# A change to a kernel

A Trainium2 kernel in raw Bass. Each change is traced through the code before it is run; then its result is given, and at the end why.

## The inputs

From the reference program:

~~~python
kernel_name = 'mk_vit_tower_d1_tok_img2048_r4_cd74d9'
~~~

The reference program's inputs, by name, type and shape:

~~~text
x: float32 [16, 256, 64, 2]
L0_tok_log_dt: float32 [256]
L0_tok_B_ri: float32 [256, 64, 2]
L0_tok_inv_A_real: float32 [256, 64]
L0_tok_A_imag: float32 [256, 64]
L0_attn_w_qkv: float32 [512, 1536]
L0_attn_b_qkv: float32 [1536]
L0_attn_pool_q: float32 [4, 512]
L0_attn_w_lm_qkv: float32 [512, 1536]
L0_attn_b_lm_qkv: float32 [1536]
L0_attn_w_lm_out: float32 [512, 512]
L0_attn_b_lm_out: float32 [512]
L0_attn_w_l2t_q: float32 [512, 512]
L0_attn_b_l2t_q: float32 [512]
L0_attn_w_l2t_out: float32 [512, 512]
L0_attn_b_l2t_out: float32 [512]
L0_attn_w_lm_kv: float32 [512, 1024]
L0_attn_b_lm_kv: float32 [1024]
L0_attn_w_out: float32 [512, 512]
L0_attn_b_out: float32 [512]
L0_attn_w_gate: float32 [512, 32]
L0_attn_b_gate: float32 [32]
L0_ffn_w_gate: float32 [2048, 512]
L0_ffn_w_up: float32 [2048, 512]
L0_ffn_w_down: float32 [512, 2048]
~~~

## The kernel

This version passes the check below. Parts that the changes do not touch are left out, as marked.

~~~python
import math
from contextlib import ExitStack, contextmanager
import concourse.bass as bass
import numpy as np
from concourse import mybir
ALU = mybir.AluOpType
ACT = mybir.ActivationFunctionType
AX = mybir.AxisListType
F32 = mybir.dt.float32
BF16 = mybir.dt.bfloat16
FP8 = mybir.dt.float8e4
U32 = mybir.dt.uint32
P = 128
BATCH = 16
TOK = 256
D = 512
NST = 64
H = 32
DH = 16
M = 4
S = 64
NBLK = TOK // S
NL = NBLK * M
ROWS = BATCH * NL
I = 2048
KC = D // P
# ... lines 27 to 29 left out
SCALE = DH ** -0.5
# ... lines 31 to 69 left out
    def __init__(self, eng, sem, per=0, turn=None):
        self.eng, self.sem, self.per, self.turn, self.n = eng, sem, per, turn, 0
# ... lines 72 to 82 left out
    def __init__(self, sem, per=1):
        self.sem, self.per = sem, per
# ... lines 85 to 90 left out
def tokenizer(nc, A, K, consts_d, h_d):
    CH = 16
    CS = 13
    NCH = TOK // CH
    ctx = ExitStack()
    with ctx:
        def sb(name, shape, dt=F32):
            return ctx.enter_context(nc.sbuf_tensor(name, shape, dt))
        def sem(name):
            return nc.alloc_semaphore(name)
# ... lines 101 to 112 left out
        W = sb("tk_w", [P, 2, TOK, 8])
# ... lines 114 to 118 left out
        R, hs = (W[:, k].rearrange("p t b -> p (t b)").rearrange("p (u t a) -> p u t a", u=2, t=CH)
                 for k in range(2))
        ps = [ctx.enter_context(nc.psum_tensor(f"tk_ps{i}", [P, 512], F32)) for i in range(8)]
# ... lines 122 to 153 left out
        block = ctx.enter_context(nc.Block())
        @block.sync
        def _(sp):
            sp.dma_start(cst[:], consts_d).then_inc(s_ld, 16)
            sp.dma_start(ldt[:], A["L0_tok_log_dt"].rearrange("(a p) -> p a", p=P)).then_inc(s_ld, 16)
            sp.dma_start(iar[:], A["L0_tok_inv_A_real"].rearrange("(a p) n -> p a n", p=P)).then_inc(s_ld, 16)
            sp.dma_start(aim[:], A["L0_tok_A_imag"].rearrange("(a p) n -> p a n", p=P)).then_inc(s_ld, 16)
            sp.dma_start(bri[:], A["L0_tok_B_ri"].rearrange("(a p) n r -> p a n r", p=P)).then_inc(s_ld, 16)
# ... lines 162 to 165 left out
            sp.dma_start(K.bias_rows[:, 0:gate0], bias[0:gate0].partition_broadcast(P)).then_inc(K.s_bias, 16)
            sp.dma_start(K.bias_rows[:, gate0 + H:], bias[gate0:].partition_broadcast(P)).then_inc(K.s_bias, 16)
# ... lines 168 to 176 left out
        def _(act):
# ... lines 178 to 239 left out
        def _(dve):
# ... lines 241 to 345 left out
            for ch in range(NCH):
# ... lines 347 to 355 left out
                dve.tensor_tensor(L[:, u, 0, 0:CS], L[:, u, 0, 0:CS], L[:, u, 1, 0:CS], ALU.add).then_inc(l_ready, 1)
                dve.wait_ge(sin_ready, ch + 1)
                dve.wait_ge(s_er, ch // 2 + 1)
                dve.tensor_tensor(R[:, u], nf[:, u], ER[:, t0:t0 + CH], ALU.mult).then_inc(r_ready, 1)
# ... lines 360 to 362 left out
        def _(pe):
# ... lines 364 to 397 left out
class PoolAttention:
    def __init__(self, nc, ctx, name):
        def sb(n, shape, dt=F32):
            return ctx.enter_context(nc.sbuf_tensor(f"{name}_{n}", shape, dt))
        def count(n, per=1):
            return PerTile(nc.alloc_semaphore(f"{name}_{n}"), per)
# ... lines 404 to 409 left out
        self.zeroed = nc.alloc_semaphore(f"{name}_zeroed")
        self.scores = count("scores")
# ... lines 412 to 418 left out
        self.lm = count("lm")
# ... lines 420 to 425 left out
    def vector_max(self, dve, t, bank):
        dve.wait_ge(self.scores.sem, self.scores.upto(t))
# ... lines 428 to 440 left out
    def tensor_transpose(self, pe, t, bank, ident):
        pe.wait_ge(self.prob.sem, self.prob.upto(t))
        pe.transpose(bank[:, P:2 * P], self.pa[:].rearrange("p b s -> p (b s)"), ident).then_inc(self.ptp.sem, 1)
# ... lines 444 to 455 left out
    def vector_pick(self, dve, t, bank, headm, out):
        dve.wait_ge(self.sums.sem, self.sums.upto(t))
        dve.wait_ge(self.lm.sem, self.lm.done(t, 1))
# ... lines 459 to 464 left out
        ins.then_inc(self.lm.sem, 1)
def attention_local(nc, A, K, h_s, q_s, k_s, v_s, o_s):
    ctx = ExitStack()
    with ctx:
        def sb(name, shape, dt=F32):
            return ctx.enter_context(nc.sbuf_tensor("al_" + name, shape, dt))
        def sem(name):
            return nc.alloc_semaphore("al_" + name)
# ... lines 473 to 479 left out
        bias_rows = K.bias_rows
# ... lines 481 to 491 left out
        xn = sb("xn", [P, 2, D])
# ... lines 493 to 512 left out
        ps = ctx.enter_context(nc.psum_tensor("al_ps", [P, 8, 512], F32))
        s_w = sem("s_w")
# ... lines 515 to 531 left out
        s_bits = sem("bits")
# ... lines 533 to 552 left out
        block = ctx.enter_context(nc.Block())
        @block.sync
        def _(sp):
            for q in (*hx_in, *v_out, *qk_out, *o_out):
                q.credit(sp)
            for T in range(2):
                sp.dma_start(hx[:, T], h_s[T * P:(T + 1) * P, 0]).then_inc(hx_in[T].sem, 16)
            wv = A["L0_attn_w_qkv"].rearrange("(c p) n -> p c n", p=P)
            sp.dma_start(w[:, :, 2 * D:gate0], wv[:, :, 2 * D:gate0]).then_inc(s_w, 16)
            sp.dma_start(w[:, :, gate0 + H:], wv[:, :, gate0:]).then_inc(s_w, 16)
            sp.dma_start(w[:, :, gate0:gate0 + H], A["L0_attn_w_gate"].rearrange("(c p) n -> p c n", p=P)
                         ).then_inc(s_w, 16)
# ... lines 565 to 574 left out
            def weights(n):
                sp.wait_ge(wv_r.sem, wv_r.done(n, 1))
                for u, x in enumerate(weight_sources(n)):
                    sp.dma_start(qwt[:, u], x).then_inc(wq_in.sem, 16)
            weights(0)
            for n in (1, 2):
                for T in range(2):
                    sp.wait_ge(xn_r.sem, xn_r.upto((n - 1) * 2 + T))
                    sp.dma_start(hx[:, T], h_s[T * P:(T + 1) * P, n]).then_inc(hx_in[T].sem, 16)
            def element(i, last=False):
                for T in range(2):
                    t = i * 2 + T
                    row = lambda x: x[bass.ds(t, 1)].rearrange("a p d -> (a p) d")
                    if last and T == 1:
                        sp.wait_ge(q_p.sem, q_p.upto(t))
                        bias = A["L0_attn_b_lm_qkv"]
                        sp.dma_start(K.weights(0, 3 * D), A["L0_attn_w_lm_qkv"].rearrange("(c p) n -> p c n", p=P)
                                     ).then_inc(K.s_lm, 16)
                        sp.dma_start(K.lm_b[:, 0:2 * KC], bias[0:2 * D].rearrange("(c p) -> p c", p=P)
                                     ).then_inc(K.s_lm, 16)
                        sp.dma_start(K.lm_b[:, 2 * KC:], bias[2 * D:].partition_broadcast(P)).then_inc(K.s_lm, 16)
# ... lines 596 to 600 left out
                    sp.dma_start(row(q_s), qT[:, T].rearrange("p c t -> p (c t)")).then_inc(qk_out[T].sem, 16)
# ... lines 602 to 610 left out
                    sp.dma_start(row(o_s), o[:, T]).then_inc(o_out[T].sem, 16)
# ... lines 612 to 624 left out
        def _(pool):
# ... lines 626 to 629 left out
            def rope_sums(t):
                for part, ready, free, out in ((1, kr_r, kT_p, ks_r), (0, qr_r, qT_p, qs_r)):
# ... lines 632 to 634 left out
                    pool.tensor_tensor(qk[:, part * D:(part + 1) * D].rearrange("p (h d) -> p h d", d=DH), r1[:, heads],
                                       r2[:, heads], ALU.add).then_inc(out.sem, 1)
# ... lines 637 to 669 left out
        def _(act):
# ... lines 671 to 675 left out
            def turned(t, T):
# ... lines 677 to 682 left out
            def values(t, i, T):
                act.wait_ge(vg_a.sem, vg_a.upto(t))
                act.wait_ge(v_out[T].sem, v_out[T].done(i, 1))
                act.activation(v[:, T, 0:half], ps[:, 2, 0:half], ACT.Copy)
                act.wait_ge(qr_r.sem, qr_r.done(t, 1))
                act.activation(tg[:], ps[:, 2, half:half + H], ACT.Tanh, scale=0.5).then_inc(tg_r.sem, 1)
                act.wait_ge(vg_b.sem, vg_b.upto(t))
                act.activation(v[:, T, half:], ps[:, 3, 0:half], ACT.Copy).then_inc(vs_r.sem, 1)
# ... lines 691 to 698 left out
            def key_bias():
                act.activation(ps[:, 5], bias_rows[:, D:2 * D], ACT.Copy).then_inc(bk_r.sem, 1)
            def query_bias():
                act.activation(ps[:, 4], bias_rows[:, 0:D], ACT.Copy).then_inc(bq_r.sem, 1)
            def value_bias():
                act.activation(ps[:, 2, 0:half + H], bias_rows[:, 2 * D:gate0 + H], ACT.Copy)
                act.activation(ps[:, 3, 0:half], bias_rows[:, gate0 + H:], ACT.Copy).then_inc(bv_r.sem, 1)
            act.wait_ge(s_bits, 1)
# ... lines 707 to 773 left out
        def _(dve):
# ... lines 775 to 803 left out
            def gates(t, i, T):
                dve.wait_ge(tg_r.sem, tg_r.upto(t))
                dve.wait_ge(o_out[T].sem, o_out[T].done(i, 1))
                dve.tensor_scalar(omg[:, T], tg[:], -0.5, 0.5, ALU.mult, ALU.add)
                dve.tensor_scalar(o[:, T, D:], tg[:], 0.5, 0.5, ALU.mult, ALU.add)
# ... lines 809 to 833 left out
            dve.tensor_scalar(pqs[:], pqs[:], SCALE, None, ALU.mult).then_inc(s_set, 1)
# ... lines 835 to 892 left out
        def _(pe):
# ... lines 894 to 908 left out
            def values(t, T):
                pe.wait_ge(xT_r.sem, xT_r.upto(t))
                pe.wait_ge(bv_r.sem, bv_r.upto(t))
                project(ps[:, 2, 0:half + H], T, slice(2 * D, gate0 + H)).then_inc(vg_a.sem, 1)
                project(ps[:, 3, 0:half], T, slice(gate0 + H, 3 * D + H)).then_inc(vg_b.sem, 1)
            for bank in (2, 3, 5, 4):
                ins = pe.matmul(ps[:, bank], K.identb[:], caus[:].rearrange("p h s -> p (h s)"), start=True, stop=True)
            ins.then_inc(s_bits, 1)
# ... lines 917 to 919 left out
            pe.wait_ge(s_w, 16 * 3)
# ... lines 921 to 927 left out
            def element(i, last=False):
                for T in range(2):
# ... lines 930 to 946 left out
                    ins.then_inc(att.scores.sem, 1)
# ... lines 948 to 955 left out
                    for k in range(KC):
                        for b in range(2):
                            for g in range(4):
                                rows = slice(32 * g, 32 * g + 32)
# ... lines 960 to 993 left out
def landmark_attention(nc, A, K, k_s, v_s):
    ctx = ExitStack()
    with ctx:
        def sb(name, shape, dt=F32):
            return ctx.enter_context(nc.sbuf_tensor("la_" + name, shape, dt))
        def sem(name):
            return nc.alloc_semaphore("la_" + name)
        c = K.c
        ident = c("ident")
        w, wo, wq = K.weights(0, 3 * D), sb("wo", [P, KC, D]), sb("wq", [P, KC, D])
        bqk, bv = K.lm_b[:, 0:2 * KC], K.lm_b[:, 2 * KC:]
        bo, bq = sb("bo", [P, KC]), sb("bq", [P, KC])
# ... lines 1006 to 1016 left out
        ps = ctx.enter_context(nc.psum_tensor("la_ps", [P, 8, 512], F32))
        s_w, s_w2 = K.s_lm, sem("w2_in")
        s_set, s_qk_p, s_qk, s_kbd, s_v_p, s_v = (sem(n) for n in ("set", "qkp", "qkc", "kbdc", "vp", "vc"))
        s_s, s_mx, s_sub, s_exp, s_pt, s_pta, s_pv, s_rd, s_lo = (sem(n) for n in (
            "s", "mxc", "sub", "exp", "pt", "pta", "pv", "rd", "loc"))
        s_lot, s_lotc, s_op, s_lm, s_qp, s_q = (sem(n) for n in ("lot", "lotc", "op", "lm", "qp", "qc"))
        block = ctx.enter_context(nc.Block())
        @block.sync
        def _(sp):
            sp.dma_start(wo[:], A["L0_attn_w_lm_out"].rearrange("(c p) n -> p c n", p=P)).then_inc(s_w2, 16)
            sp.dma_start(bo[:], A["L0_attn_b_lm_out"].rearrange("(c p) -> p c", p=P)).then_inc(s_w2, 16)
            sp.dma_start(wq[:], A["L0_attn_w_l2t_q"].rearrange("(c p) n -> p c n", p=P)).then_inc(s_w2, 16)
            sp.dma_start(bq[:], A["L0_attn_b_l2t_q"].rearrange("(c p) -> p c", p=P)).then_inc(s_w2, 16)
            for i in range(2):
                sp.dma_start(K.lt_k[:, i].rearrange("p t c d -> p t (c d)"),
                             k_s[2 * i:2 * i + 2].rearrange("a p d -> p a d")).then_inc(K.s_lt[i], 16)
                sp.dma_start(K.lt_v[:, i], v_s[2 * i:2 * i + 2].rearrange("a p d -> p a d")).then_inc(K.s_lt[2 + i], 16)
            sp.wait_ge(s_v_p, 2)
            bias = A["L0_attn_b_lm_kv"]
            sp.dma_start(K.weights(0, D), A["L0_attn_w_l2t_out"].rearrange("(c p) n -> p c n", p=P)
                         ).then_inc(K.s_lk, 16)
            sp.dma_start(K.weights(D, 2 * D), A["L0_attn_w_lm_kv"].rearrange("(c p) n -> p c n", p=P)
                         ).then_inc(K.s_lk, 16)
            sp.dma_start(K.lk_b[:, 0:KC], A["L0_attn_b_l2t_out"].rearrange("(c p) -> p c", p=P)).then_inc(K.s_lk, 16)
            sp.dma_start(K.lk_b[:, KC:2 * KC], bias[0:D].rearrange("(c p) -> p c", p=P)).then_inc(K.s_lk, 16)
            sp.dma_start(K.lk_b[:, 2 * KC:], bias[D:].partition_broadcast(P)).then_inc(K.s_lk, 16)
        @block.scalar
        def _(act):
            act.wait_ge(s_w, 48)
            for m in range(2 * KC):
                act.wait_ge(s_qk_p, m + 1)
                act.activation(qkT[:, m], ps[:, m, 0:ROWS], ACT.Identity, bias=bqk[:, m:m + 1]).then_inc(s_qk, 1)
            def exp(n):
                for g in range(4):
                    act.wait_ge(s_sub, 4 * n + g + 1)
                    act.activation(p[:, n % 2, g], p[:, n % 2, g], ACT.Exp).then_inc(s_exp, 1)
            exp(0)
            for n in range(4):
                for g in range(4):
                    act.wait_ge(s_pt, 4 * n + g + 1)
                    act.activation(pT[:, n % 2, g], ps[:, 4 * (n % 2) + g], ACT.Copy).then_inc(s_pta, 1)
                if n < 3:
                    exp(n + 1)
            for R in range(2):
                act.wait_ge(s_lot, R + 1)
                act.activation(loT[:, :, R * P:(R + 1) * P], ps[:, R].rearrange("p (c t) -> p c t", c=KC), ACT.Copy
                               ).then_inc(s_lotc, 1)
        @block.vector
        def _(dve):
            dve.tensor_scalar(kpar[:], c("par"), SCALE, None, ALU.mult).then_inc(s_set, 1)
# ... lines 1067 to 1075 left out
            dve.wait_ge(s_w, 48)
            for R in range(2):
                dve.wait_ge(s_v_p, R + 1)
                dve.tensor_tensor(v[:, R, :, 0:DH], ps[:, R].rearrange("p (h d) -> p h d", d=DH),
                                  bv[:].rearrange("p (h d) -> p h d", d=DH), ALU.add).then_inc(s_v, 1)
# ... lines 1081 to 1093 left out
            def outputs(n):
                R, hf, u = n // 2, n % 2, n % 2
# ... lines 1096 to 1111 left out
            for m in range(KC):
                dve.wait_ge(s_op, m + 1)
                dve.scalar_tensor_tensor(K.lmfT[:, m], ps[:, 4 + m, 0:ROWS], bo[:, m:m + 1], K.lmfT[:, m],
                                         ALU.add, ALU.add).then_inc(s_lm, 1)
            for m in range(KC):
                dve.wait_ge(s_qp, m + 1)
                dve.tensor_scalar(K.l2qT[:, :, m], ps[:, m, 0:ROWS].rearrange("p (i r) -> p i r", r=NL), bq[:, m:m + 1],
                                  SCALE, ALU.add, ALU.mult).then_inc(s_q, 1)
        @block.tensor
        def _(pe):
            pe.wait_ge(s_w, 48)
# ... lines 1123 to 1127 left out
            for R in range(2):
                pe.wait_ge(s_qk, R + 1)
# ... lines 1130 to 1135 left out
            pe.wait_ge(s_v, 2)
            def scores(n):
                R, hf, u = n // 2, n % 2, n % 2
                if n >= 2:
                    pe.wait_ge(s_lo, n - 1)
                for g in range(4):
                    pe.matmul(ps[:, 4 * u + g], K.identb[:], mask[:].rearrange("p a k -> p (a k)"), start=True,
                              stop=False, skip_group_check=True)
                for j in range(2):
                    for g in range(4):
                        rows = slice(32 * g, 32 * g + 32)
                        cc = 2 * hf + j
                        ins = pe.matmul(ps[:, 4 * u + g, j * 256:(j + 1) * 256], qkT[rows, cc, R * P:(R + 1) * P],
                                        kbd[rows, cc, R].rearrange("p r k -> p (r k)"), start=False, stop=True,
                                        skip_group_check=True)
                ins.then_inc(s_s, 1)
# ... lines 1152 to 1155 left out
            for n in range(4):
                R, hf, u = n // 2, n % 2, n % 2
# ... lines 1158 to 1181 left out
            for m in range(KC):
# ... lines 1183 to 1185 left out
                ins.then_inc(s_op, 1)
            pe.wait_ge(s_lm, KC)
# ... lines 1188 to 1192 left out
def landmarks_from_tokens(nc, K, k_s, v_s):
    ctx = ExitStack()
    with ctx:
        def sb(name, shape, dt=F32):
            return ctx.enter_context(nc.sbuf_tensor("lt_" + name, shape, dt))
        def sem(name):
            return nc.alloc_semaphore("lt_" + name)
# ... lines 1200 to 1208 left out
        ps = ctx.enter_context(nc.psum_tensor("lt_ps", [P, 7, 512], F32))
# ... lines 1210 to 1212 left out
        s_k, s_v = K.s_lt[0:2], K.s_lt[2:4]
        s_zero, s_ql, s_sc, s_max, s_exp, s_rec, s_norm, s_tr, s_copy, s_sum, s_lmx, s_pick, s_still = (sem(n) for n in (
            "zero", "ql", "sc", "max", "exp", "rec", "norm", "tr", "copy", "sums", "lmxr", "pick", "still"))
        block = ctx.enter_context(nc.Block())
        @block.sync
        def _(sp):
            for i in range(2, BATCH):
                u = i % 2
                sp.wait_ge(s_sc, i - 1)
                sp.dma_start(kT[:, u].rearrange("p t c d -> p t (c d)"),
                             k_s[2 * i:2 * i + 2].rearrange("a p d -> p a d")).then_inc(s_k[u], 16)
                sp.wait_ge(s_sum, i - 1)
                sp.dma_start(v[:, u], v_s[2 * i:2 * i + 2].rearrange("a p d -> p a d")).then_inc(s_v[u], 16)
        @block.gpsimd
        def _(pool):
            pool.memset(still[:], 0.0).then_inc(s_still, 1)
            pool.memset(pT[:], 0.0).then_inc(s_zero, 1)
        @block.scalar
        def _(act):
# ... lines 1232 to 1257 left out
        def _(dve):
# ... lines 1259 to 1305 left out
        def _(pe):
            def scores(i):
                u = i % 2
                pe.wait_ge(s_k[u], 16 * (i // 2 + 1))
                pe.wait_ge(s_ql, i + 1)
                if i >= 2:
                    pe.wait_ge(s_exp, i - 1)
                for y in range(Y):
                    T, b = y // 2, y % 2
                    for k in range(KC):
                        ins = pe.matmul(scores_b(u)[32 * k:32 * k + 32, y * S:(y + 1) * S],
                                        ql[:, u, k, y], kT[:, u, T, k, b * S:(b + 1) * S],
                                        start=True, stop=True)
                ins.then_inc(s_sc, 1)
# ... lines 1320 to 1328 left out
            def sums(i):
                u = i % 2
                pe.wait_ge(s_v[u], 16 * (i // 2 + 1))
# ... lines 1332 to 1340 left out
            def stream():
                for _ in range(2):
                    pe.matmul(ps[:, 6], K.identb[:], still[:], start=True, stop=True)
            pe.wait_ge(s_still, 1)
            for _ in range(4):
                stream()
            scores(0)
            for i in range(BATCH):
                transposes(i)
                stream()
                if i + 1 < BATCH:
# ... lines 1352 to 1409 stand in the diff
    st(eng.tensor_reduce(ebits.bitcast(F32), x, AX.X, ALU.max, apply_absolute_value=True))
    st(eng.tensor_scalar(ebits, ebits, EXP_MASK, None, ALU.bitwise_and))
    st(eng.tensor_scalar(ebits, ebits, float(lo), float(hi), ALU.max, ALU.min))
    st.mark(eng.tensor_scalar(inv.bitcast(U32), ebits, -1.0, float((254 + inv_offset) << 23), ALU.mult, ALU.add))
    st(eng.tensor_scalar(back, ebits.bitcast(F32), 2.0 ** back_offset, None, ALU.mult))
RSQRT_SEED = 0x5F3759DF
def rsqrt_steps(dve, st, var, ve, y, t):
    st(dve.tensor_scalar(ve, var, EPS_LN, None, ALU.add))
    st(dve.tensor_scalar(t.bitcast(U32), ve.bitcast(U32), 1, None, ALU.logical_shift_right))
    st(dve.tensor_scalar(y.bitcast(U32), t.bitcast(U32), -1.0, float(RSQRT_SEED), ALU.mult, ALU.add))
    for _ in range(3):
        st(dve.tensor_tensor(t, y, y, ALU.mult))
        st(dve.scalar_tensor_tensor(t, t, -0.5, ve, ALU.mult, ALU.mult))
        st(dve.scalar_tensor_tensor(y, t, 1.5, y, ALU.add, ALU.mult))
def attention_global(nc, A, K, ctx, ps, h_s, q_s, o_s, gv_s, h1_s):
    def sb(name, shape, dt=F32):
        return ctx.enter_context(nc.sbuf_tensor("ag_" + name, shape, dt))
    def sem(name):
        return nc.alloc_semaphore("ag_" + name)
# ... lines 1429 to 1435 stand in the diff
    qT, gate, o, h = sb("qT", [P, 2, 2, KC, P]), sb("gate", [P, 2, 2, H]), sb("o", [P, 2, 2, D]), sb("h", [P, 2, 2, D])
    floor = sb("floor", [P, 2 * H])
    mx, sm, sg = sb("mx", [P, 2 * H]), sb("sm", [P, 2 * H]), sb("sg", [P, 2 * H])
    p, pT = sb("p", [P, 2, D]), sb("pT", [P, 2, KC, P])
# ... lines 1440 to 1443 left out
    xn, xv = sb("xn", [P, 2, D]), sb("xv", [P, 2, D])
# ... lines 1445 to 1447 left out
    s_w, s_b, s_set, s_d, s_pl, s_bits, bias_r = (sem(n) for n in ("w_in", "b_in", "set", "d", "pl", "bits", "bias"))
    q_in, o_in, h_in, g_in, gv_in = ([sem(f"{n}{u}") for u in range(2)] for n in (
        "q_in", "o_in", "h_in", "g_in", "gv_in"))
    h1_out = sem("h1_out")
    mask_r, eb_r = sem("mask"), sem("eb_r")
    gbk_r, gbd_r, s_p, sub_r, exp_r, sg_r, pt_p, pt_r, pv_p, a2_r, a_r, at_p, at_r = (sem(n) for n in (
# ... lines 1454 to 1460 stand in the diff
        return x[2 * i:2 * i + 2].rearrange("a p d -> p a d")
    def sync(sp):
        def queries(i):
            if i >= 2:
# ... lines 1465 to 1470 stand in the diff
                sp.dma_start(gvr[r * NL:(r + 1) * NL, i % 2], gv_s[i * NL:(i + 1) * NL]).then_inc(gv_in[i % 2], 16)
        def gates(i):
            if i >= 2:
                sp.wait_ge(sg_r, i - 1)
            sp.dma_start(gate[:, i % 2], rows_of(o_s, i)[:, :, D:]).then_inc(g_in[i % 2], 16)
        def local(i):
            if i >= 2:
                sp.wait_ge(a_r, i - 1)
            sp.dma_start(o[:, i % 2], rows_of(o_s, i)[:, :, 0:D]).then_inc(o_in[i % 2], 16)
        def residual(i):
            if i >= 2:
                sp.wait_ge(h1_t, 2 * i - 2)
            sp.dma_start(h[:, i % 2], h_s[:, i].rearrange("(b p) d -> p b d", p=P)).then_inc(h_in[i % 2], 16)
        def store(i):
            sp.wait_ge(h1_t, 2 * i + 2)
            sp.dma_start(rows_of(h1_s, i), h1[:]).then_inc(h1_out, 16)
        def quantized(i):
            sp.wait_ge(xq_r, i + 1)
            for T in range(2):
# ... lines 1490 to 1504 stand in the diff
            if 2 <= j + 3 < BATCH:
                local(j + 3)
            if some(j - 2):
                quantized(j - 2)
            if 2 <= j + 4 < BATCH:
                gates(j + 4)
            if some(j):
                store(j)
            if 2 <= j + 2 < BATCH:
                residual(j + 2)
            if 2 <= j + 5 < BATCH:
                queries(j + 5)
            if 2 <= j + 5 < BATCH:
                values(j + 5)
        quantized(BATCH - 2)
        return quantized
    def gpsimd(pool):
        def scaled(i):
            pool.wait_ge(ex_r, i + 1)
            pool.tensor_tensor(xv[:].rearrange("p t (k s) -> p (t k) s", s=QB),
                               xn[:].rearrange("p t (k s) -> p (t k) s", s=QB),
                               inv[:, :, None].to_broadcast([P, 32, QB]), ALU.mult).then_inc(xv_r, 1)
        def gated_sum(i):
# ... lines 1528 to 1531 left out
            pool.tensor_tensor(a[:], a2[:], o[:, i % 2], ALU.add).then_inc(a_r, 1)
        ps_ = Steps(pool, s_pl)
        def deviations(i):
            pool.wait_ge(mv_r, i + 1)
            for _ in range(3):
                ps_(pool.tensor_tensor(t1[:], y[:], y[:], ALU.mult))
                ps_(pool.tensor_tensor(t1[:], t1[:], ve[:], ALU.mult))
                ps_(pool.tensor_scalar(t1[:], t1[:], -0.5, 1.5, ALU.mult, ALU.add))
# ... lines 1540 to 1554 left out
            if some(j - 1):
                scaled(j - 1)
            if some(j):
                deviations(j)
        quantized(BATCH - 2)
# ... lines 1560 to 1566 stand in the diff
                                     scale=c("headm")[:, n:n + 1])
            ins.then_inc(gbk_r, 1)
        def values(i):
            act.wait_ge(gv_in[i % 2], 128 * (i // 2 + 1))
            if i:
                act.wait_ge(pv_p, i)
            rows = gvr[:, i % 2].rearrange("p (c h d) -> p c h d", c=KC, h=8)
            for n in range(8):
                ins = act.activation(gvbd[:, :, n], rows[:, :, n], ACT.Copy, scale=c("headm")[:, n:n + 1])
            ins.then_inc(gbd_r, 1)
# ... lines 1577 to 1584 left out
        def rows(i):
# ... lines 1586 to 1589 left out
        def normalised(i):
# ... lines 1591 to 1593 left out
            for T in range(2):
                ins = act.activation(xn[:, T], h1[:, T], ACT.Identity, bias=nmr[:, T:T + 1], scale=y[:, T:T + 1])
            ins.then_inc(xn_r, 1)
        def bias(i, T):
            if i:
# ... lines 1599 to 1604 stand in the diff
        def masked(i):
            if i:
                act.wait_ge(sub_r, i)
            for T in range(2):
# ... lines 1609 to 1617 stand in the diff
                rows(j + 1)
            if some(j + 2):
                probs(j + 2)
            if some(j + 1):
                bias(j + 1, 0)
# ... lines 1623 to 1629 left out
            if some(j + 4):
                keys(j + 4)
            if 0 < j + 3 < BATCH:
                values(j + 3)
        return normalised
    def vector(dve):
# ... lines 1636 to 1639 left out
        def softmax(i):
            dve.wait_ge(s_p, i + 1)
            s3 = ps[:, 0:2].rearrange("p b (h l) -> p (b h) l", l=NL)
            ls(dve.tensor_reduce(mx[:], s3, AX.X, ALU.max))
            ls(dve.tensor_tensor(mx[:].rearrange("p (b h) -> p b h", b=2), mx[:].rearrange(
                "p (b h) -> p b h", b=2), c("rvalid")[:, :, None].to_broadcast([P, 2, H]), ALU.mult))
            if i:
                dve.wait_ge(pt_p, i)
            dve.tensor_tensor(p[:].rearrange("p b (h l) -> p (b h) l", l=NL), s3,
                              mx[:, :, None].to_broadcast([P, 2 * H, NL]), ALU.subtract).then_inc(sub_r, 1)
# ... lines 1650 to 1659 left out
        def gated(i):
# ... lines 1661 to 1664 left out
            dve.tensor_tensor(a2[:].rearrange("p b (h d) -> p (b h) d", d=DH),
                              ps[:, 4:6].rearrange("p b (h d) -> p (b h) d", d=DH),
                              sg[:, :, None].to_broadcast([P, 2 * H, DH]), ALU.mult).then_inc(a2_r, 1)
        def residual(i, T):
            dve.wait_ge(op_p, 2 * i + T + 1)
            if T == 0:
                dve.wait_ge(h_in[i % 2], 16 * (i // 2 + 1))
                if i:
                    dve.wait_ge(h1_out, 16 * i)
                    dve.wait_ge(xn_r, i)
            dve.tensor_tensor(h1[:, T], ps[:, op_bank[T]], h[:, i % 2, T], ALU.add).then_inc(h1_t, 1)
            dve.wait_ge(h1_t, 2 * i + T + 1)
            ls.mark(dve.bn_stats(bn[:, T], h1[:, T]))
        def statistics(i):
# ... lines 1679 to 1684 left out
            ls(dve.tensor_scalar(ve[:], mv[:, :, 1], EPS_LN, None, ALU.add))
            if i:
                dve.wait_ge(xn_r, i)
            dve.tensor_scalar(y[:].bitcast(U32), ve[:].bitcast(U32), -0.5, float(RSQRT_SEED), ALU.mult, ALU.add
                              ).then_inc(mv_r, 1)
        def block_maxima(i):
            dve.wait_ge(xn_r, i + 1)
            ls(dve.tensor_reduce(eb[:].bitcast(F32), blocks(xn[:]), AX.X, ALU.max, apply_absolute_value=True))
        def exponents(i):
# ... lines 1694 to 1699 left out
            dve.tensor_scalar(inv[:].bitcast(U32), eb[:], -1.0, float((254 - 4) << 23), ALU.mult, ALU.add
                              ).then_inc(ex_r, 1)
            dve.tensor_scalar(back[:], eb[:].bitcast(F32), 2.0 ** 4, None, ALU.mult).then_inc(eb_r, 1)
        def quantized(i):
            dve.wait_ge(xv_r, i + 1)
            if i:
                dve.wait_ge(xq_r, i)
# ... lines 1707 to 1713 stand in the diff
                sums(j + 2)
            if some(j - 1):
                block_maxima(j - 1)
            if some(j):
                residual(j, 0)
# ... lines 1719 to 1722 left out
            if some(j):
                residual(j, 1)
                statistics(j)
            if some(j - 1):
                quantized(j - 1)
            if some(j + 3):
# ... lines 1729 to 1737 stand in the diff
                if i == 0:
                    pe.wait_ge(s_w, 16)
            pe.wait_ge(bias_r, 2 * i + T + 1)
            out = ps[:, op_bank[T]]
            for k in range(KC):
                ins = pe.matmul(out, aT[:, T, k], w[:, k], start=False, stop=True, skip_group_check=True)
            ins.then_inc(op_p, 1)
        def turned(src, bank, out):
            for T in range(2):
                for k in range(KC):
                    ins = pe.matmul(ps[:, bank + T, k * P:(k + 1) * P], src[:, T, k * P:(k + 1) * P], ident,
                                    start=(k == 0), stop=True, is_transpose=True, skip_group_check=True)
            ins.then_inc(out, 1)
        def rows(i):
            pe.wait_ge(a_r, i + 1)
            turned(a, 4, at_p)
        def probs(i):
# ... lines 1755 to 1759 left out
            turned(p, 2, pt_p)
        def scores(i):
            pe.wait_ge(q_in[i % 2], 16 * (i // 2 + 1))
            pe.wait_ge(gbk_r, i + 1)
            pe.wait_ge(mask_r, i + 1)
            for T in range(2):
                for k in range(KC):
                    ins = pe.matmul(ps[:, T, k * P:(k + 1) * P], qT[:, i % 2, T, k],
                                    gkbd[:, k].rearrange("p h l -> p (h l)"), start=False, stop=True,
                                    skip_group_check=True)
            ins.then_inc(s_p, 1)
        def sums(i):
            pe.wait_ge(pt_r, i + 1)
# ... lines 1773 to 1784 stand in the diff
            if some(j + 1):
                rows(j + 1)
            if some(j + 2):
                probs(j + 2)
            if some(j + 3):
                scores(j + 3)
# ... lines 1791 to 1793 left out
def ffn(nc, K, ctx, ps, attended, h1_s, out):
    def sb(name, shape, dt=F32):
        return ctx.enter_context(nc.sbuf_tensor("ff_" + name, shape, dt))
    def count(name, per=1):
        return PerTile(nc.alloc_semaphore("ff_" + name), per)
# ... lines 1799 to 1813 left out
    s_d, s_bits = nc.alloc_semaphore("ff_d"), nc.alloc_semaphore("ff_bits")
    s_tick, s_tickp = (nc.alloc_semaphore(f"ff_tick{k}") for k in range(2))
    NU = 4
    def sync(sp, tail):
        for q in (*h1_in, *y_out, *zt_in):
            q.credit(sp)
        def residual(t, T):
            sp.wait_ge(res_r.sem, res_r.done(t, 2))
            sp.wait_ge(attended.h1_out, 16 * (t // 2 + 1))
            sp.dma_start(h1[:, T], h1_s[bass.ds(t, 1)].rearrange("a p d -> (a p) d")).then_inc(h1_in[T].sem, 16)
# ... lines 1824 to 1853 left out
    def scalar(act, tail):
        for q in (sg_r, y_r, res_r):
            q.credit(act)
        act.wait_ge(s_bits, 1)
# ... lines 1858 to 1862 left out
        def residual(i, T):
            act.wait_ge(h1_in[T].sem, h1_in[T].upto(i))
            act.wait_ge(y_r.sem, y_r.done(i * 2 + T, 2))
            act.activation(acc[T], h1[:, T], ACT.Copy).then_inc(res_r.sem, 1)
# ... lines 1867 to 1924 left out
    def tensor(pe):
# ... lines 1926 to 1930 left out
        ins.then_inc(s_bits, 1)
# ... lines 1932 to 1938 left out
        def gates(q, t, hf):
            pe.wait_ge(sg_r.sem, sg_r.done(q, 1))
            if q % NU == 0:
                pe.wait_ge(attended.xt_in, 32 * (q // NU + 1))
            project(gate, K.wgT, g_p, t, hf)
# ... lines 1944 to 1967 left out
        for q in range(2):
            gates(q, 0, q)
# ... lines 1970 to 1976 left out
class Kept:
    def __init__(self, nc, ctx):
        self.cst = ctx.enter_context(nc.sbuf_tensor("cst", [P, NCONST], F32))
        self.identb = ctx.enter_context(nc.sbuf_tensor("identb", [P, P], BF16))
        self.eps = ctx.enter_context(nc.sbuf_tensor("eps", [P, 1], F32))
        self.bias_rows = ctx.enter_context(nc.sbuf_tensor("bias_rows", [P, 3 * D + H], F32))
        self.s_bias = nc.alloc_semaphore("bias_early")
        self.eps_ln = self.eps[:]
    def stages(self, nc, ctx):
        self.gkT = ctx.enter_context(nc.sbuf_tensor("gkT", [P, KC, ROWS], F32))
# ... lines 1987 to 1992 stand in the diff
        a, b = CAT[name]
        return self.cst[:, a:b]
# ... lines 1995 to 2007 stand in the diff
def phase(nc):
    before = nc.snapshot_sems()
    yield
    nc.clear_and_free_semaphores(nc.allocated_since(before))
    nc.all_engine_barrier()
# ... lines 2013 to 2016 left out
def attention_and_ffn(nc, A, K, h_s, q_s, o_s, gv_s, h1_s, out):
    last = BATCH - 1
    with ExitStack() as ctx:
        ps = ctx.enter_context(nc.psum_tensor("af_ps", [P, 8, 512], F32))
        attended = attention_global(nc, A, K, ctx, ps, h_s, q_s, o_s, gv_s, h1_s)
        sync, gpsimd, scalar, vector, tensor = ffn(nc, K, ctx, ps, attended, h1_s, out)
        block = ctx.enter_context(nc.Block())
        @block.sync
        def _(sp):
            quantized = attended.sync(sp)
            sync(sp, lambda j: quantized(last))
        @block.gpsimd
        def _(pool):
            scaled, quantized = attended.gpsimd(pool)
            gpsimd(pool, lambda j: (scaled, quantized)[j](last))
        @block.scalar
        def _(act):
            normalised = attended.scalar(act)
            scalar(act, lambda j: normalised(last))
        @block.vector
        def _(dve):
            block_maxima, exponents, quantized = attended.vector(dve)
            def tail(j):
                if j == 0:
                    block_maxima(last)
                    exponents(last)
                else:
                    quantized(last)
            vector(dve, tail)
        @block.tensor
        def _(pe):
            attended.tensor(pe)
            tensor(pe)
def build(nc, A, consts_d, out):
    def scratch(name, shape, dt=F32):
        return nc.dram_tensor(name, shape, dt, kind="Internal").ap()
    NT = 2 * BATCH
    h_s = scratch("h_s", (TOK, BATCH, D))
    q_s, k_s, v_s = (scratch(n, (NT, P, D)) for n in ("q_s", "k_s", "v_s"))
    o_s = scratch("o_s", (NT, P, D + H))
    with ExitStack() as ctx:
        ctx.enter_context(nc.allow_non_contiguous_dma(reason="a few thousand scalars of parameters"))
        K = Kept(nc, ctx)
        with phase(nc):
            tokenizer(nc, A, K, consts_d, h_s)
        K.stages(nc, ctx)
        gv_s = scratch("gv_s", (ROWS, D))
        with ExitStack() as landmarks:
            K.shared_weights(nc, landmarks)
            with phase(nc):
                attention_local(nc, A, K, h_s, q_s, k_s, v_s, o_s)
            K.early(nc, landmarks)
            with phase(nc):
# ... lines 2070 to 2081 stand in the diff
        'L0_attn_w_lm_kv', 'L0_attn_b_lm_kv', 'L0_attn_w_out', 'L0_attn_b_out', 'L0_attn_w_gate',
        'L0_attn_b_gate', 'L0_ffn_w_gate', 'L0_ffn_w_up', 'L0_ffn_w_down']
_OUTS = [((BATCH, TOK, D), 'float32')]
def kernel(**inputs):
    import numpy as _np
# ... lines 2087 to 2091 left out
    for name in _INS:
        a = _np.ascontiguousarray(inputs[name])
        arrays[f"in_{name}_dram"] = a
        args[name] = nc.dram_tensor(f"in_{name}_dram", a.shape, _mybir.dt.from_np(a.dtype), kind="ExternalInput").ap()
# ... lines 2096 to 2098 left out
    for i, (shape, dtype) in enumerate(_OUTS):
        dt = _mybir.dt.from_np(_np.dtype(dtype))
        outs.append(nc.dram_tensor(f"out_{i}_dram", shape, dt, kind="ExternalOutput").ap())
# ... lines 2102 to 2105 left out
~~~

## The check

Each version is built for the chip and then run in the instruction-level simulator with its race detector on. The run must end, and the outputs must be finite and agree with the reference within bounds. A version can fail by a data race, a semaphore race, a deadlock, NaN or inf, wrong values, a read of memory that it has not written, or a refusal by the build. The simulator fills memory that was never written with NaN and refuses most reads of bytes that still belong to an earlier tile.

## Change 1, to the kernel above

~~~diff
--- before.py
+++ after.py
@@ -1352,58 +1352,6 @@
                     scores(i + 1)
                 stream()
                 sums(i)
-def landmark_keys(nc, A, K, gv_s):
-    ctx = ExitStack()
-    with ctx:
-        def sb(name, shape, dt=F32):
-            return ctx.enter_context(nc.sbuf_tensor("lk_" + name, shape, dt))
-        def sem(name):
-            return nc.alloc_semaphore("lk_" + name)
-        wo, wkv = K.weights(0, D), K.weights(D, 2 * D)
-        bo, bk, bv = K.lk_b[:, 0:KC], K.lk_b[:, KC:2 * KC], K.lk_b[:, 2 * KC:]
-        gv = sb("gv", [P, 2, D])
-        ps = ctx.enter_context(nc.psum_tensor("lk_ps", [P, 8, 512], F32))
-        s_w = K.s_lk
-        s_op, s_lm, s_kp, s_vp, s_v, s_out = (sem(n) for n in ("op", "lm", "kp", "vp", "v", "out"))
-        block = ctx.enter_context(nc.Block())
-        @block.sync
-        def _(sp):
-            for R in range(2):
-                sp.wait_ge(s_v, R + 1)
-                sp.dma_start(gv_s[R * P:(R + 1) * P], gv[:, R]).then_inc(s_out, 16)
-            sp.wait_ge(s_out, 32)
-        @block.vector
-        def _(dve):
-            dve.wait_ge(s_w, 80)
-            for m in range(KC):
-                dve.wait_ge(s_op, m + 1)
-                dve.scalar_tensor_tensor(K.lmfT[:, m], ps[:, m, 0:ROWS], bo[:, m:m + 1], K.lmfT[:, m],
-                                         ALU.add, ALU.add).then_inc(s_lm, 1)
-            for m in range(KC):
-                dve.wait_ge(s_kp, m + 1)
-                dve.tensor_scalar(K.gkT[:, m], ps[:, 4 + m, 0:ROWS], bk[:, m:m + 1], SCALE, ALU.add, ALU.mult)
-            for R in range(2):
-                dve.wait_ge(s_vp, R + 1)
-                dve.tensor_tensor(gv[:, R], ps[:, R], bv, ALU.add).then_inc(s_v, 1)
-        @block.tensor
-        def _(pe):
-            pe.wait_ge(s_w, 80)
-            for m in range(KC):
-                for k in range(KC):
-                    ins = pe.matmul(ps[:, m, 0:ROWS], wo[:, k, m * P:(m + 1) * P], K.roT[:, k],
-                                    start=(k == 0), stop=(k == KC - 1))
-                ins.then_inc(s_op, 1)
-            pe.wait_ge(s_lm, KC)
-            for m in range(KC):
-                for k in range(KC):
-                    ins = pe.matmul(ps[:, 4 + m, 0:ROWS], wkv[:, k, m * P:(m + 1) * P], K.lmfT[:, k],
-                                    start=(k == 0), stop=(k == KC - 1))
-                ins.then_inc(s_kp, 1)
-            for R in range(2):
-                for k in range(KC):
-                    ins = pe.matmul(ps[:, R], K.lmfT[:, k, R * P:(R + 1) * P], wkv[:, k, D:],
-                                    start=(k == 0), stop=(k == KC - 1))
-                ins.then_inc(s_vp, 1)
 EXP_MASK = 0x7F800000
 def block_exponents(eng, st, x, ebits, inv, back, inv_offset, back_offset):
     lo, hi = 3 << 23, 249 << 23
@@ -1429,7 +1377,9 @@
     c = K.c
     ident = c("ident")
     w = sb("w", [P, KC, D])
-    b_rows = sb("b_rows", [P, D])
+    b_rows = K.bias_rows[:, 2 * D:3 * D]
+    wo, wkv = K.weights(0, D), K.weights(D, 2 * D)
+    bo, bk, bv = K.lk_b[:, 0:KC], K.lk_b[:, KC:2 * KC], K.lk_b[:, 2 * KC:]
     gvr = sb("gvr", [P, 2, D])
     gkbd = sb("gkbd", [P, KC, 8, NL])
     gvbd = sb("gvbd", [P, KC, 8, DH])
@@ -1454,7 +1404,10 @@
         "gbk", "gbd", "s", "sub", "exp", "sgr", "ptp", "ptr", "pv", "a2_r", "a_r", "atp", "atr"))
     op_p, h1_t, mv_r, nm_r, xn_r, ex_r, xv_r, x8_r, xq_r, xt_in = (sem(n) for n in (
         "op", "h1t", "mvr", "nmr_r", "xnr", "exr", "xvr", "x8r", "xqr", "xt_in"))
-    op_bank = (2, 6)
+    op_bank, gk_bank = (2, 6), (6, 7, 2, 3)
+    lko_p, lm_r, gk_p, gk_r, gv_p, gv_r = (sem(n) for n in ("lkop", "lmr", "gkp", "gkr", "gvp", "gvr_r"))
+    gv_out = [sem(f"gv_out{R}") for R in range(2)]
+    gv = xn
     def some(i):
         return 0 <= i < BATCH
     def rows_of(x, i):
@@ -1465,6 +1418,10 @@
                 sp.wait_ge(s_p, i - 1)
             sp.dma_start(qT[:, i % 2].rearrange("p b c t -> p b (c t)"), rows_of(q_s, i)).then_inc(q_in[i % 2], 16)
         def values(i):
+            if i == 0:
+                sp.wait_ge(gv_out[0], 16)
+            if i == 2:
+                sp.wait_ge(gv_out[1], 16)
             if i >= 2:
                 sp.wait_ge(gbd_r, i - 1)
             for r in range(8):
@@ -1490,15 +1447,19 @@
                 sp.dma_start_transpose(K.xqT[:, :, (i * 2 + T) * P:(i * 2 + T + 1) * P], xq[:, T]
                                        ).then_inc(xt_in, 16)
         queries(0)
-        values(0)
+        gates(0)
         queries(1)
-        gates(0)
         local(0)
         sp.dma_start(w[:], A["L0_attn_w_out"].rearrange("(c p) n -> p c n", p=P)).then_inc(s_w, 16)
         sp.dma_start(b_rows[:], A["L0_attn_b_out"].partition_broadcast(P)).then_inc(s_b, 16)
+        sp.wait_ge(gv_r, 1)
+        sp.dma_start(gv_s[0:P], gv[:, 0]).then_inc(gv_out[0], 16)
+        gates(1)
+        values(0)
+        residual(0)
         values(1)
-        residual(0)
-        gates(1)
+        sp.wait_ge(gv_r, 2)
+        sp.dma_start(gv_s[P:2 * P], gv[:, 1]).then_inc(gv_out[1], 16)
         local(1)
         residual(1)
         for j in range(-3, BATCH):
@@ -1560,7 +1521,9 @@
         return scaled, quantized
     def scalar(act):
         def keys(i):
-            if i:
+            if i == 0:
+                act.wait_ge(gk_r, KC)
+            else:
                 act.wait_ge(s_p, i)
             for n in range(8):
                 ins = act.activation(gkbd[:, :, n], K.gkT[:, :, i * NL:(i + 1) * NL], ACT.Copy,
@@ -1599,6 +1562,7 @@
                 act.wait_ge(h1_t, 2 * i - 1 + T)
             if i == T == 0:
                 act.wait_ge(s_b, 16)
+                act.wait_ge(s_bits, 2)
             if T == 0:
                 act.wait_ge(pt_r, min(i + 2, BATCH))
             act.activation(ps[:, op_bank[T]], b_rows[:], ACT.Copy).then_inc(bias_r, 1)
@@ -1609,9 +1573,9 @@
                 ins = act.activation(ps[:, T].rearrange("p (h l) -> p h l", l=NL),
                                      c("gmask")[:, None, T * NL:(T + 1) * NL].to_broadcast([P, H, NL]), ACT.Copy)
             ins.then_inc(mask_r, 1)
-        keys(0)
         act.wait_ge(s_bits, 1)
         masked(0)
+        keys(0)
         values(0)
         for j in range(-3, BATCH):
             if some(j + 1):
@@ -1707,7 +1671,22 @@
             dve.wait_ge(eb_r, i + 1)
             dve.tensor_scalar(x8[:], xv[:], 7.5 / 64, -7.5 / 64, ALU.min, ALU.max, saturate=False
                               ).then_inc(x8_r, 1)
-        for j in range(-3, BATCH):
+        def values_rows(R):
+            dve.wait_ge(gv_p, R + 1)
+            dve.tensor_tensor(gv[:, R], ps[:, 4 + R], bv, ALU.add).then_inc(gv_r, 1)
+        dve.wait_ge(K.s_lk, 80)
+        for m in range(KC):
+            dve.wait_ge(lko_p, m + 1)
+            dve.scalar_tensor_tensor(K.lmfT[:, m], ps[:, 4 + m, 0:ROWS], bo[:, m:m + 1], K.lmfT[:, m],
+                                     ALU.add, ALU.add).then_inc(lm_r, 1)
+        for m in range(KC):
+            dve.wait_ge(gk_p, m + 1)
+            dve.tensor_scalar(K.gkT[:, m], ps[:, gk_bank[m], 0:ROWS], bk[:, m:m + 1], SCALE, ALU.add, ALU.mult
+                              ).then_inc(gk_r, 1)
+        values_rows(0)
+        softmax(0)
+        values_rows(1)
+        for j in range(-2, BATCH):
             if some(j + 1):
                 gated(j + 1)
             if some(j + 2):
@@ -1729,9 +1708,35 @@
                 softmax(j + 3)
         return block_maxima, exponents, quantized
     def tensor(pe):
-        for bank in (0, 1, *op_bank):
-            ins = pe.matmul(ps[:, bank], K.identb[:], K.wdT[:, 0], start=True, stop=True)
-        ins.then_inc(s_bits, 1)
+        def bits(banks):
+            for bank in banks:
+                ins = pe.matmul(ps[:, bank], K.identb[:], K.wdT[:, 0], start=True, stop=True)
+            ins.then_inc(s_bits, 1)
+        def landmark_rows():
+            for m in range(KC):
+                for k in range(KC):
+                    ins = pe.matmul(ps[:, 4 + m, 0:ROWS], wo[:, k, m * P:(m + 1) * P], K.roT[:, k],
+                                    start=(k == 0), stop=(k == KC - 1))
+                ins.then_inc(lko_p, 1)
+        def landmark_keys():
+            pe.wait_ge(lm_r, KC)
+            for m in range(KC):
+                for k in range(KC):
+                    ins = pe.matmul(ps[:, gk_bank[m], 0:ROWS], wkv[:, k, m * P:(m + 1) * P], K.lmfT[:, k],
+                                    start=(k == 0), stop=(k == KC - 1))
+                ins.then_inc(gk_p, 1)
+        def landmark_values(R):
+            for k in range(KC):
+                ins = pe.matmul(ps[:, 4 + R], K.lmfT[:, k, R * P:(R + 1) * P], wkv[:, k, D:],
+                                start=(k == 0), stop=(k == KC - 1))
+            ins.then_inc(gv_p, 1)
+        bits((0, 1))
+        pe.wait_ge(K.s_lk, 80)
+        landmark_rows()
+        landmark_keys()
+        landmark_values(0)
+        pe.wait_ge(gk_r, KC)
+        bits(op_bank)
         def project(i, T):
             if T == 0:
                 pe.wait_ge(at_r, i + 1)
@@ -1773,12 +1778,16 @@
             pe.wait_ge(gbd_r, i + 1)
             if i:
                 pe.wait_ge(at_r, i)
+            else:
+                pe.wait_ge(gv_r, 2)
             for T in range(2):
                 for k in range(KC):
                     ins = pe.matmul(ps[:, 4 + T, k * P:(k + 1) * P], pT[:, T, k],
                                     gvbd[:, k].rearrange("p h d -> p (h d)"), start=True, stop=True)
             ins.then_inc(pv_p, 1)
-        for j in range(-3, BATCH):
+        scores(0)
+        landmark_values(1)
+        for j in range(-2, BATCH):
             if some(j):
                 project(j, 0)
                 project(j, 1)
@@ -1987,6 +1996,12 @@
         self.wgT = ctx.enter_context(nc.sbuf_tensor("wgT", [P, KC, I], BF16))
         self.wuT = ctx.enter_context(nc.sbuf_tensor("wuT", [P, KC, I], BF16))
         self.wdT = ctx.enter_context(nc.sbuf_tensor("wdT", [P, I // P, D], BF16))
+        rows = KC * ROWS
+        turned = ctx.enter_context(nc.sbuf_tensor("turned", [P, 2 * rows + KC * (3 * D + H)], F32))
+        self.xqT = turned[:, 0:KC * BATCH * P].bitcast(BF16).rearrange("p (c t) -> p c t", c=KC)
+        self.lmfT, self.roT = (turned[:, u * rows:(u + 1) * rows].rearrange("p (c r) -> p c r", c=KC) for u in range(2))
+        self.w = turned[:, 2 * rows:]
+        self.lk_b = ctx.enter_context(nc.sbuf_tensor("lk_b", [P, 2 * KC + D], F32))
         self.s_lm, self.s_lk, self.s_ag = (nc.alloc_semaphore(f"{n}_early") for n in ("lm", "lk", "ag"))
         self.s_lt = [nc.alloc_semaphore(f"lt_early{u}") for u in range(4)]
     def c(self, name):
@@ -1995,13 +2010,9 @@
     def weights(self, first, cols):
         return self.w[:, KC * first:KC * (first + cols)].rearrange("p (c n) -> p c n", c=KC)
     def shared_weights(self, nc, ctx):
-        self.lmfT = ctx.enter_context(nc.sbuf_tensor("lmfT", [P, KC, ROWS], F32))
         self.l2qT = ctx.enter_context(nc.sbuf_tensor("l2qT", [P, BATCH, KC, NL], F32))
-        self.roT = ctx.enter_context(nc.sbuf_tensor("roT", [P, KC, ROWS], F32))
-        self.w = ctx.enter_context(nc.sbuf_tensor("w", [P, KC * (3 * D + H)], F32))
         self.lm_b = ctx.enter_context(nc.sbuf_tensor("lm_b", [P, 2 * KC + D], F32))
     def early(self, nc, ctx):
-        self.lk_b = ctx.enter_context(nc.sbuf_tensor("lk_b", [P, 2 * KC + D], F32))
         self.lt_k = ctx.enter_context(nc.sbuf_tensor("lt_k", [P, 2, 2, KC, P], F32))
         self.lt_v = ctx.enter_context(nc.sbuf_tensor("lt_v", [P, 2, 2, D], F32))
 @contextmanager
@@ -2070,12 +2081,9 @@
                 landmark_attention(nc, A, K, k_s, v_s)
             with phase(nc):
                 landmarks_from_tokens(nc, K, k_s, v_s)
-            with phase(nc):
-                landmark_keys(nc, A, K, gv_s)
         h1_s = scratch("h1_s", (NT, P, D))
-        with nc.sbuf_tensor("xqT", [P, KC, NT * P], BF16) as K.xqT:
-            with phase(nc):
-                attention_and_ffn(nc, A, K, h_s, q_s, o_s, gv_s, h1_s, out)
+        with phase(nc):
+            attention_and_ffn(nc, A, K, h_s, q_s, o_s, gv_s, h1_s, out)
 _INS = ['x', 'L0_tok_log_dt', 'L0_tok_B_ri', 'L0_tok_inv_A_real', 'L0_tok_A_imag', 'L0_attn_w_qkv',
         'L0_attn_b_qkv', 'L0_attn_pool_q', 'L0_attn_w_lm_qkv', 'L0_attn_b_lm_qkv', 'L0_attn_w_lm_out',
         'L0_attn_b_lm_out', 'L0_attn_w_l2t_q', 'L0_attn_b_l2t_q', 'L0_attn_w_l2t_out', 'L0_attn_b_l2t_out',
~~~

### Trace

1. Hunks in order.
 - `landmark_keys` is removed as a phase.
 - `attention_global`: `b_rows` becomes `K.bias_rows[:, 2 * D:3 * D]`; `wo, wkv, bo, bk, bv` are named there.
 - Eight new semaphores, `gk_bank = (6, 7, 2, 3)` and `gv = xn`.
 - Sync: `values` waits for `gv_out`; the prologue is reordered; two stores go to `gv_s`.
 - ACT: `keys(0)` waits for `gk_r`, `bias` waits for `s_bits` 2, and `masked(0)` moves ahead of `keys(0)`.
 - DVE: landmark work and `softmax(0)` come before a loop starting at -2.
 - PE: `bits` splits in two, landmark matmuls are added, and `sums(0)` waits for `gv_r` 2.
 - `stages`: one tensor `turned` holds `xqT` over `lmfT`, `roT` and `w`; `lk_b` moves there.
 - `build`: the phase and the `xqT` tensor go.

2. Layout of `turned`. ROWS = 16*16 = 256, so `rows` = 4*256 = 1024. The width is 2048 + 4*(1536+32) = 8320 floats. `lmfT` is 0:1024, `roT` 1024:2048, `w` from 2048. `weights(0, D)` is 2048:4096 and `weights(D, 2 * D)` is 4096:8192. `xqT` takes 0:8192, which is 16384 bf16, or c=4 by t=4096 = NT*P. Shapes agree, and `xqT` covers every landmark matmul operand, so its first write must come after their last read.

3. First write of `xqT`: `sp.wait_ge(xq_r, i + 1)` with i=0, then the transposes. The chain back is `xq_r`, `x8_r`/`xv_r`, `xn_r`, `nm_r`, `statistics(0)`, `residual(0, T)`, which has `dve.wait_ge(op_p, ...)`. `op_p` comes from `project(0, 0)`, issued on PE after `landmark_values(1)`, the last reader of `lmfT` and `wkv`. The Trainium skill says matmuls start and complete in program order, so the increment covers that read. DVE's reads of `lmfT` precede `residual(0)` on DVE and were signalled by `lm_r`. Ordered.

4. Who fills the landmark operands? `lk_b` and `weights(0, D)`, `weights(D, 2 * D)` get five DMAs on `K.s_lk` in `landmark_attention`: 5*16 = 80. PE waits `K.s_lk` 80 before `landmark_rows`, and DVE waits 80 before using `bo`, `bk`, `bv`. `s_lk` is allocated in `stages`, outside any `phase`, so no phase clears it. `lk_b` is now allocated before its DMA, and it outlives the `landmarks` stack. `roT` and `lmfT` are written in phases that end in `all_engine_barrier`.

5. PSUM, by hand. `bits((0, 1))` writes banks 0, 1 and brings `s_bits` to 1. `landmark_rows` writes 4..7, and DVE reads each after `lko_p` m+1. `landmark_keys` waits `lm_r` 4, so all four are read before banks 6, 7, 2, 3 are written. `landmark_values(0)` writes bank 4, read already, while DVE reads 6, 7, 2, 3: different banks. `pe.wait_ge(gk_r, KC)` precedes `bits(op_bank)` on 2 and 6, while DVE may read bank 4. ACT's `masked(0)` writes 0, 1 only after `s_bits` 1, and PE is then on other banks.

6. Bank 5: `landmark_values(1)` writes it after `scores(0)`; its previous reader signalled `lm_r`. DVE reads it in `values_rows(1)` after `gv_p` 2. `sums(0)` writes banks 4 and 5 after `pe.wait_ge(gv_r, 2)`, so neither read is overtaken. `bias(0, 0)` writes bank 2 after `s_bits` 2, and bank 6 follows on the same queue. `scores(0)` uses `start=False` on banks 0, 1, whose bits no later `start` has cleared. Bank 6 gets all 512 columns set again by the second `bits`, after the keys covered only 256.

7. Can `s_bits` 1 be met by a wrong increment? Both come from PE in order, so the first always meets it.

8. Deadlock by hand. PE to `landmark_values(0)` needs only `s_lk` and DVE's `lm_r`. DVE needs `lko_p`, `gk_p`, `gv_p` 1; none of these depends on ACT. Then `softmax(0)` needs `s_p` 1 from `scores(0)`, which needs `q_in` (queued first on sync), `gbk_r` 1 (ACT `keys(0)` after `gk_r` 4) and `mask_r` 1 (after `s_bits` 1). ACT then blocks in `values(0)` until `gv_in[0]` 128; sync issues those after `gv_out[0]` 16, which follows `gv_r` 1. DVE's `values_rows(0)` precedes `softmax(0)`, so this progresses. Sync's `wait_ge(gv_r, 2)` needs `values_rows(1)`, after `scores(0)`, whose inputs are all queued earlier. `values(2)` on sync waits `gv_out[1]` 16 and `gbd_r` 1, both from work already issued. No cycle.

9. Skipped trips. PE at j=-3 had `project(-3)`, `rows(-2)`, `probs(-1)`, `scores(0)`; only the last is live and it is now explicit. DVE at j=-3 had only `softmax(0)` live among printed lines. The left-out ones at the end of PE's loop are not shown.

10. `gv = xn`: does `normalised(0)` overwrite it while a store still reads? Half 0: `values(0)` waits `gv_out[0]`, and `h1` of element 0 descends from `gv_in[0]` through `gbd_r`, `sums(0)`, `gated(0)`, the projection. Half 1 is harder: `values(0)` and `values(1)` are issued before the `gv_out[1]` store, so the data chain of element 0 does not cover it. Does anything else on ACT?

11. ACT's loop ends each trip with `if 0 < j + 3 < BATCH: values(j + 3)`. At j=-1 that is `values(2)`, which waits `gv_in[0]` 128*(2//2+1) = 256. Sync issues that second set only after `sp.wait_ge(gv_out[1], 16)`. `normalised(last)` is left to the tail; inside the loop, even at j=0, `normalised(0)` would follow `values(2)` in ACT's FIFO. So half 1 is fully read before `xn` is overwritten.

12. DRAM `gv_s`: `values(i)` reads rows 16i:16i+16. i=0 and i=1 lie in 0:128 and follow `gv_out[0]`; everything from i=2 follows both. `gv_out` has one DMA per semaphore, so 16 is exact.

13. `b_rows` in `bias_rows`: its columns were last read by ACT in `attention_local`, closed by barriers; ACT waits `s_b` 16 before the new read. The fill by `s_bias` belongs to earlier phases.

14. Operands: `values_rows` takes one PSUM and one SBUF input and writes SBUF; the others are moved instructions with new bank numbers. `gkT` is read by ACT after `gk_r` 4. Arithmetic is unchanged.

15. Space. In the last phase `turned` 33280 + `lk_b` 2080 = 35360 B replaces `xqT` 32768 + `b_rows` 2048 = 34816: +544 B. `attention_local` grows by 2080 B. The totals cannot be formed from printed lines.

16. Forecast: no race or cycle was found. The riskiest access is `normalised(0)` writing `xn[:, 1]` over the `gv_out[1]` store, closed by `sp.wait_ge(gv_out[1], 16)` in `values(2)` with ACT's wait on `gv_in[0]`. Residual risk is an unseen line or SBUF space. A pass is expected.

Verdict before the run: it passes the check (chance of passing: 82 in 100).

### Result

The version passed the check. It also gave the right result on a Trainium2 chip.

## Why change 1 passed

A near version failed with a data race:

~~~text
PsumBankConflict: PSUM bank conflict (core 0): PE WRITE(af_ps) and the earlier DVE READ(af_ps) both use PSUM bank 5, partitions 0-31, and nothing orders them: the earlier instruction is DVE instruction #1527 and engine PE is only synchronized with DVE instructions through #1526.
Prior Instruction I-15853 : DVE TensorTensor wait:S[ag_gvp]>=2 out=[dt.float32@ag_xn_set+512:[[1024, 128], [1, 512]]] in=[dt.float32@af_ps_set+2560:[[4096, 128], [1, 512]], dt.float32@lk_b_set+8:[[520, 128], [1, 512]]] op=AluOpType.add  update:S[ag_gvr_r]++1
[cut]
~~~

From that version to this one:

~~~diff
--- before.py
+++ after.py
@@ -1779,4 +1779,6 @@
             if i:
                 pe.wait_ge(at_r, i)
+            else:
+                pe.wait_ge(gv_r, 2)
             for T in range(2):
                 for k in range(KC):
~~~

The weakest place is PSUM bank 5. `landmark_values(1)` fills `ps[:, 4 + R]` with R=1, and DVE reads it in `values_rows(1)`, placed after `softmax(0)`. `sums(0)` then writes `ps[:, 4 + T, ...]`, bank 5 at T=1. Its printed waits `pt_r` and `gbd_r` do not cover that read: `pt_r` descends from `softmax(0)`, which DVE issues before `values_rows(1)`. Only the added `pe.wait_ge(gv_r, 2)` does, because `gv_r` reaches 2 when that read completes.

The near version lacks exactly this `else` branch with its wait. Its message names the DVE read: wait `ag_gvp` >= 2, offset 2560 = 5*512, update `ag_gvr_r`. PE was synchronized through #1526, likely the end of `softmax(0)`, and the read is #1527. The part of the message shown does not name the PE write; it is `sums(0)`, since the added wait stands there, runs only for i=0, and removes the fault.

The deciding rule stands in the message, nothing orders the pair, and in the Trainium skill's PSUM page, which says two engines on one bank and quadrant collide with an error and wrong data. In the kernel before the change, `sums(0)` needed no such wait: `landmark_keys` was a separate `phase`, ended by `nc.all_engine_barrier()`. The near version on a chip: not run. This version gave the right result there.

The trace in hindsight. Step 6 decided it: it named `values_rows(1)` reading bank 5 and closed it with `pe.wait_ge(gv_r, 2)`, the line whose absence the near version's message shows. It did not say why `pt_r` and `gbd_r` fall short.

Recounted: eight semaphores, 8320 floats, 8192 for `xqT`, +544 B, `gv_in[0]` at 256.

Step 3's chain through `nm_r`, `xn_r` and `xq_r` and step 11's place of `normalised(0)` rest partly on left-out lines; step 9 says so of its own. The pass settles the open doubt on SBUF space in step 15, and shows no race or deadlock found in the simulated run.

To carry over. When work from a barrier-closed phase is merged into a pipelined one and shares its PSUM banks, check that the first new writer of each bank is ordered after the last reader's completion. A chain through an earlier instruction of the same reading engine does not cover a read issued after it.
